# A change to a kernel

A Trainium2 kernel in raw Bass for eight cores. Each change is traced through the code before it is run; then its result is given, and at the end why.

## The inputs

From the reference program:

~~~python
kernel_name = 'mk_seq_postln_d1_jaxref_2048_fbcebd'
def setup_inputs(seed: int = 0):
    np.random.seed(seed)
    _w = jnp.asarray
    def _L0_attn_setup():
        import jax, jax.numpy as jnp
        import numpy as np
        D_MODEL = 2048
        N_HEADS = 16
        HEAD_DIM = D_MODEL // N_HEADS
        NEG_BIG = -1e+30
        key = jax.random.key(seed)
        ks = jax.random.split(key, 9)
        B, T = (2, 2048)
        s_in = 1.0 / np.sqrt(D_MODEL)
        s_hd = 1.0 / np.sqrt(D_MODEL)
        return {'q_input': jax.random.normal(ks[0], (B, T, D_MODEL), dtype=jnp.float32), 'Wq': jax.random.normal(ks[1], (D_MODEL, D_MODEL), dtype=jnp.float32) * s_in, 'bq': jnp.zeros((D_MODEL,), dtype=jnp.float32), 'Wk': jax.random.normal(ks[2], (HEAD_DIM, D_MODEL), dtype=jnp.float32) * s_in, 'bk': jnp.zeros((HEAD_DIM,), dtype=jnp.float32), 'Wv': jax.random.normal(ks[3], (HEAD_DIM, D_MODEL), dtype=jnp.float32) * s_in, 'bv': jnp.zeros((HEAD_DIM,), dtype=jnp.float32), 'Wo': jax.random.normal(ks[4], (D_MODEL, D_MODEL), dtype=jnp.float32) * s_hd, 'bo': jnp.zeros((D_MODEL,), dtype=jnp.float32)}
    _L0_attn_in = _L0_attn_setup()
    def _L0_ffn_setup():
        import jax, jax.numpy as jnp
        import numpy as np
        B, S, D, H = (4, 2048, 2048, 8192)
        def fwht(x):
            orig_shape = x.shape
            n = orig_shape[-1]
            x = x.reshape(-1, n)
            h = 1
            while h < n:
                xb = x.reshape(-1, n // (2 * h), 2, h)
                a = xb[:, :, 0, :]
                b = xb[:, :, 1, :]
                x = jnp.stack([a + b, a - b], axis=2).reshape(-1, n)
                h *= 2
            scale = jnp.asarray(1.0 / np.sqrt(n), dtype=x.dtype)
            return (x * scale).reshape(orig_shape)
        key = jax.random.key(seed)
        kx, k1, k2, k3 = jax.random.split(key, 4)
        x = jax.random.normal(kx, (B, S, D), dtype=jnp.float32)
        W1 = jax.random.normal(k1, (H, D), dtype=jnp.float32) * (1.0 / np.sqrt(D))
        W2 = jax.random.normal(k2, (D, H), dtype=jnp.float32) * (1.0 / np.sqrt(H))
        W3 = jax.random.normal(k3, (H, D), dtype=jnp.float32) * (1.0 / np.sqrt(D))
        return {'x': x, 'W1': W1, 'W2': W2, 'W3': W3}
    _L0_ffn_in = _L0_ffn_setup()
    _d = {
        "L0_attn_q_input": _L0_attn_in["q_input"],
        "L0_attn_Wq": _L0_attn_in["Wq"],
        "L0_attn_bq": _L0_attn_in["bq"],
        "L0_attn_Wk": _L0_attn_in["Wk"],
        "L0_attn_bk": _L0_attn_in["bk"],
        "L0_attn_Wv": _L0_attn_in["Wv"],
        "L0_attn_bv": _L0_attn_in["bv"],
        "L0_attn_Wo": _L0_attn_in["Wo"],
        "L0_attn_bo": _L0_attn_in["bo"],
        "L0_ffn_W1": _L0_ffn_in["W1"],
        "L0_ffn_W2": _L0_ffn_in["W2"],
        "L0_ffn_W3": _L0_ffn_in["W3"],
    }
    _x0 = _d["L0_attn_q_input"]
    _d["L0_attn_q_input"] = jax.random.normal(jax.random.fold_in(jax.random.key(seed), 1), (2, 4096, 2048), dtype=_x0.dtype)
    del _x0
    return _d
~~~

## The kernel

This version passes the check below. Parts that the changes do not touch are left out, as marked.

~~~python
import contextlib
import numpy as np
import ml_dtypes
import concourse.bass as bass
import concourse.mybir as mybir
from concourse.alu_op_type import AluOpType as ALU
from concourse.bass_utils import run_bass_kernel_spmd
F32 = mybir.dt.float32
BF16 = mybir.dt.bfloat16
U8 = mybir.dt.uint8
AF = mybir.ActivationFunctionType
AX = mybir.AxisListType
B, T, D, HN, HD, HF = 2, 4096, 2048, 16, 128, 8192
DC = D // 128
J = 8
NG = 4
SC = float(1.0 / np.sqrt(128.0))
FW = float(1.0 / np.sqrt(8192.0))
EPS_LN = 1.0e-5
def build_program():
    nc = bass.Bass("TRN2", target_bir_lowering=False)
    XBT = nc.dram_tensor("XBT", [D, T], BF16, kind="ExternalInput")
    XW = nc.dram_tensor("XW", [128, DC * 1536], BF16, kind="ExternalInput")
    XOWN = nc.dram_tensor("XOWN", [1024, D], F32, kind="ExternalInput")
    WQH = nc.dram_tensor("WQH", [12, 128, DC * 128], BF16, kind="ExternalInput")
    WKS = nc.dram_tensor("WKS", [128, DC * 128], BF16, kind="ExternalInput")
    WVS = nc.dram_tensor("WVS", [128, DC * 128], BF16, kind="ExternalInput")
    WOS = nc.dram_tensor("WOS", [4, 128, 16 * 512], BF16, kind="ExternalInput")
    W1S = nc.dram_tensor("W1S", [64, 128, DC * 128], BF16, kind="ExternalInput")
    W3S = nc.dram_tensor("W3S", [64, 128, DC * 128], BF16, kind="ExternalInput")
    W2S = nc.dram_tensor("W2S", [4, 32, 128, 1024], BF16, kind="ExternalInput")
    BQC = nc.dram_tensor("BQC", [128, 16], F32, kind="ExternalInput")
    BKC = nc.dram_tensor("BKC", [128, 1], F32, kind="ExternalInput")
    BVR = nc.dram_tensor("BVR", [128, 128], F32, kind="ExternalInput")
    BOR = nc.dram_tensor("BOR", [128, D], F32, kind="ExternalInput")
    CONSTI = nc.dram_tensor("CONSTI", [128, 256], BF16, kind="ExternalInput")
    MASKI = nc.dram_tensor("MASKI", [128, 128], BF16, kind="ExternalInput")
    EPSI = nc.dram_tensor("EPSI", [128, 2], F32, kind="ExternalInput")
    OUT = nc.dram_tensor("OUT", [J, 128, D], F32, kind="ExternalOutput")
    X1D = nc.dram_tensor("X1D", [J, 128, D], F32)
    stack = contextlib.ExitStack()
    with stack:
        ent = stack.enter_context
        def sem(name):
            return ent(nc.semaphore(name))
        GA = ent(nc.sbuf_tensor("GA", [128, 209920], U8))
        CB = ent(nc.sbuf_tensor("CB", [128, 256], BF16))
        BQ = ent(nc.sbuf_tensor("BQ", [128, 16], F32))
        BK = ent(nc.sbuf_tensor("BK", [128, 1], F32))
        BVB = ent(nc.sbuf_tensor("BVB", [128, 128], F32))
        RS = ent(nc.sbuf_tensor("RS", [128, 16], F32))
        LNS = ent(nc.sbuf_tensor("LNS", [128, 256], F32))
        EPSB = ent(nc.sbuf_tensor("EPSB", [128, 2], F32))
        PS = ent(nc.psum_tensor("PS", [128, 4096], F32))
        pb = [PS[:, i * 512:i * 512 + 512] for i in range(8)]
        dCB = sem("dCB")
        dMask = sem("dMask")
# ... lines 58 to 63 left out
        dWV = sem("dWV")
        dXW = [sem("dXW%d" % i) for i in range(16)]
        dWQH = [sem("dWQH%d" % i) for i in range(6)]
        dXTB = [sem("dXTB%d" % i) for i in range(3)]
        dR = [sem("dR%d" % i) for i in range(8)]
        dWO = [sem("dWO%d" % i) for i in range(4)]
        dAT = [sem("dAT%d" % i) for i in range(2)]
        dX1T = sem("dX1T")
        dW1 = [sem("dW1%d" % i) for i in range(3)]
        dW3 = [sem("dW3%d" % i) for i in range(3)]
        dX1W = sem("dX1W")
        dX1R = sem("dX1R")
        dW2 = [sem("dW2%d" % i) for i in range(16)]
        dOUT = [sem("dOUT%d" % i) for i in range(8)]
        dOUTR = [sem("dOUTR%d" % i) for i in range(4)]
        tK = sem("tK")
        tV = sem("tV")
        tQ = sem("tQ")
        tQK = sem("tQK")
        tAV = sem("tAV")
        tAT = sem("tAT")
        tO = sem("tO")
        tG = sem("tG")
        tL = sem("tL")
        tH = sem("tH")
        tW2 = sem("tW2")
        tDend = sem("tDend")
        vQ = sem("vQ")
        vV = sem("vV")
        vInit = sem("vInit")
        vSum = sem("vSum")
        vRec = sem("vRec")
        vAN = sem("vAN")
        vAT = sem("vAT")
        vO = sem("vO")
        vBN = sem("vBN")
        vAggr = sem("vAggr")
        vNM = sem("vNM")
        vHM = sem("vHM")
        vX1 = sem("vX1")
        vBf = sem("vBf")
        vLast = sem("vLast")
        vD = sem("vD")
        vBN2 = sem("vBN2")
        vAggr2 = sem("vAggr2")
        vNB2 = sem("vNB2")
        vNM2 = sem("vNM2")
        sK = sem("sK")
        sQ = sem("sQ")
        sE = sem("sE")
        sLn = sem("sLn")
        sRs = sem("sRs")
        sSil = sem("sSil")
        sHid = sem("sHid")
        sLn2 = sem("sLn2")
        sRs2 = sem("sRs2")
        sNM2 = sem("sNM2")
        pMask = sem("pMask")
        pBO = sem("pBO")
        block = ent(nc.Block())
        GB = GA.bitcast(BF16)
        GF = GA.bitcast(F32)
        def vb(off, n):
            return GB[:, off // 2: off // 2 + n]
        def vf(off, n):
            return GF[:, off // 4: off // 4 + n]
        O_R = 0
        O_WO = 65536
        O_B = 131072
        O_C = 163840
        O_KT = 163840
        O_VP = 172032
        O_MASK = 180736
        O_PB = 181248
        O_AN = 191488
        O_BO = 197632
        O_XTM = 205824
        O_XTB = 0
        O_WK = 49152
        O_WQ = 57344
        O_XW = 81920
        R = vf(O_R, J * D)
        kT = vb(O_KT, 4096)
        VW = 136
        vP = vb(O_VP, 32 * VW)
        vP3 = vP.rearrange("p (s x) -> p s x", x=VW)
        maskP = vb(O_MASK, 128)
        NP = 10
        pbuf = [vb(O_PB + i * 1024, 512) for i in range(NP)]
        attn = [vb(O_AN + i * 1024, 512) for i in range(2)]
        bo = vf(O_BO, 2048)
        x1tm = vb(O_XTM, 2048)
        q5 = vb(O_B, DC * 1024).rearrange("p (k g x h) -> p k g x h", k=J, g=NG, h=4)
        q4r = vb(O_B, DC * 1024).rearrange("p (k g x) -> p k g x", k=J, g=NG)
        x1T4 = vb(O_B, DC * 1024).rearrange("p (k c x) -> p k c x", k=J, c=DC)
# ... lines 159 to 163 left out
        xw3 = vb(O_XW, DC * 1536).rearrange("p (c x) -> p c x", c=DC)
        w1b = [vb(O_C + i * 4096, 2048) for i in range(3)]
        w3b = [vb(O_C + 12288 + i * 4096, 2048) for i in range(3)]
        O_SIL = O_C + 24576
# ... lines 168 to 171 left out
        O_SPARE = O_SIL + 14336
        O_W2 = O_SIL + 16384
        NW2 = 16
        w2b = [vb(o, 1024) for o in
               [O_W2, O_W2 + 2048]
               + [O_C + sl * 4096 + o for sl in (1, 2, 0) for o in (0, 2048, 12288, 14336)]
               + [O_SIL, O_SIL + 2048]]
        O_HID = [(O_WO, O_R), (O_WO + 32768, O_R + 32768)]
        def hid_off(t, th):
            return O_HID[th][t // 32] + t % 32 * 1024
        def sum_off(i, th):
            return O_HID[th][0] + i * 2048
        def diff_off(i, th):
            if i > 0:
                return O_HID[th][1] + (i - 1) * 2048
            return O_SPARE if th == 0 else O_HID[0][1] + 15 * 2048
        def out_tile(m_at, th):
            i, r = m_at // 4, m_at % 4
            return (sum_off(i, th) if r < 2 else diff_off(i, th)) + r % 2 * 1024
        O_X1 = [O_B + k * 8192 for k in range(4)] + [O_WO + k * 8192 for k in range(4)]
        x1 = [vf(o, 2048) for o in O_X1]
        IDN = CB[:, 0:128]
        H128 = CB[:, 128:256]
        NU = J * NG
        def n_exp(k, g):
            return NG * 4 * (k * (k + 1) // 2) + g * 4 * (k + 1)
        tiles = [(k, g, it) for k in range(J) for g in range(NG) for it in range(4 * (k + 1))]
        NT = len(tiles)
        def score_bank(n):
            return (0, 1, 7)[n % 3]
        def p_tile(n):
            return pbuf[n % NP]
        def quarter_of(k, it):
            return max(0, it - 4 * k)
        def n_diag(k, g, it):
            return 4 * (k * NG + g) + it - 4 * k + 1
        def av_bank(u):
            return 2 + 2 * (u % 2)
        NL = 12
# ... lines 211 to 214 left out
        def use_of(n):
            t, th = units[n]
            return t if t < 64 - NL or th == 0 else t + NL
        def last_unit(use):
            return max(n for n in range(128) if use_of(n) == use)
        def g_bank(n):
            return (2, 4, 0, 6)[n % 4]
        LAG = 3
        UT = 2 * NG
        def turn_at(u):
            return 3 if u < NG else 5
        def kv_at(blk, v, i):
            t = 1 + 7 * (blk - 6) + 3 * v
            return t + (3 * i // 64 if v else 3 * i // 16)
        def o_from(k):
            return 26 + 78 * k
        def o_at(k, i):
            if k < J - 2:
                return o_from(k) + 70 * i // 64 + 2 * (i // 16)
            return o_from(k) + 74 * i // 32 + 2 * (i // 16) if i < 32 else NT
        def o_bank(k, oc):
            if k < J - 2:
                return 6
            return (6, 6, 6, 0)[oc] if k == J - 2 else (1, 7, 6, 0)[oc]
        def rstd_at(k):
            return o_from(k) + 78
        def norm_at(k):
            return o_from(k) + 80
        def bo_at(nn):
            k, g, it = tiles[nn]
            if k == 1 and it in (1, 2):
                return 2 * g + it - 1
            if k in (3, 4) and it in (1, 3, 5, 7) and 4 * (k - 3) + g < 6:
                return 8 + 4 * (4 * (k - 3) + g) + it // 2
            return None
        def q_bank(h):
            return 2 * h if h < 4 else 2 * (h % 2)
        def k_bank(blk):
            return 6 if blk >= 6 else 4 + 2 * (blk % 2)
        def v_bank(blk):
            return 6 if blk >= 6 else 5 + 2 * (blk % 2)
        def row_stats(k):
            return LNS[:, k * 32:k * 32 + 32]
        def d_bank(ps_, tt):
            return (0, 1, 6, 7)[tt] if ps_ % 2 else 2 + tt
        def heads(t):
            return t.rearrange("p (h x) -> p h x", h=4)
        def tensor(e):
            def mm(out, lhsT, rhs, start, stop, tp=None):
                if tp is None:
                    return e.matmul(out, lhsT, rhs, start=start, stop=stop,
                                    skip_group_check=True)
                return e.matmul(out, lhsT, rhs, start=start, stop=stop,
                                skip_group_check=True, tile_position=tp)
            def q_mm(h, c, w):
                for th in range(2):
                    m = mm(pb[q_bank(h) + th][:], w, xw3[:, c, th * 512:th * 512 + 512],
                           c == 0, c == DC - 1)
                if c == DC - 1:
                    m.then_inc(tQ, 1)
            def q_head(h):
                e.wait_ge(dWQH[(h - 4) % 6], 16 * ((h - 4) // 6 + 1))
                e.wait_ge(sQ, h - 3 if h < 6 else h - 1)
                e.wait_ge(vQ, h - 3 if h < 6 else h - 1)
                for c in range(DC):
                    q_mm(h, c, wqh[(h - 4) % 6][:, c * 128:c * 128 + 128])
            def k_mm(blk, c):
                m = mm(pb[k_bank(blk)][:], wkB[:, c * 128:c * 128 + 128],
                       xtb[blk % 3][:, c * 512:c * 512 + 512], c == 0, c == DC - 1)
                if c == DC - 1:
                    m.then_inc(tK, 1)
            def v_mm(blk, i):
                kt, c = i // 16, i % 16
                m = mm(pb[v_bank(blk)][:, kt * 128:kt * 128 + 128],
                       xtb[blk % 3][:, c * 512 + kt * 128:c * 512 + kt * 128 + 128],
                       wvB[:, c * 128:c * 128 + 128], c == 0, c == DC - 1)
                if i == 63:
                    m.then_inc(tV, 1)
            def kv_block(blk):
                if blk == 0:
# ... lines 295 to 297 left out
                    e.wait_ge(vQ, 4)
                elif blk >= 2:
                    e.wait_ge(sK, blk - 1)
                    e.wait_ge(vV, blk - 1)
                e.wait_ge(dXTB[blk % 3], 16 * (blk // 3 + 1))
                for c in range(DC):
                    k_mm(blk, c)
                for i in range(64):
                    v_mm(blk, i)
            for c in range(DC):
                e.wait_ge(dXW[c], 16)
                for h in range(4):
                    q_mm(h, c, xw3[:, c, 1024 + h * 128:1024 + h * 128 + 128])
            for h in (4, 5, 6):
                q_head(h)
            for blk in range(4):
                kv_block(blk)
                q_head(7 + blk)
            q_head(11)
            kv_block(4)
            for h in (12, 13, 14, 15):
                q_head(h)
            kv_block(5)
            def turn(u):
                e.wait_ge(vAN, u + 1)
                for j in range(4):
                    m = mm(pb[av_bank(u)][:, j * 128:j * 128 + 128],
                           attn[u % 2][:, j * 128:j * 128 + 128], IDN, True, True)
                m.then_inc(tAT, 1)
            def av(k, g, it):
                u = k * NG + g
                nn = n_exp(k, g) + it
                if it == 0 and u >= 2:
                    e.wait_ge(vAT if u - 2 < UT else vAN, u - 1)
                if it == 0 and g == 0:
                    e.wait_ge(vV, k + 1)
                q0 = quarter_of(k, it)
                if it < 4 * k:
                    e.wait_ge(sE, nn + 1)
                else:
                    e.wait_ge(pMask, n_diag(k, g, it))
                for j in range(q0, 4):
                    o = av_bank(u) * 512 + j * 256
                    m = mm(PS[:, o:o + 129], p_tile(nn)[:, j * 128:j * 128 + 128],
                           vP3[:, it, 0:129], it == 0 and j % 2 == 0, it == 4 * k + j)
                m.then_inc(tAV, 1)
            def o_mm(k, i):
# ... lines 345 to 389 left out
            for k in range(J):
                for g in range(NG):
                    u = k * NG + g
                    for it in range(4 * (k + 1)):
# ... lines 394 to 401 left out
                        mm(pb[score_bank(nn)][:, c0:512], kT[:, it * 128:it * 128 + 128],
                           q4r[:, k, g, c0:512], True, True).then_inc(tQK, 1)
                        if nn >= LAG:
                            av(*tiles[nn - LAG])
                        if 0 < u <= UT and it == turn_at(u):
                            turn(u - 1)
                        beside(nn)
# ... lines 409 to 413 left out
            def chain(n, w, bank):
                th = units[n][1]
                for c in range(DC):
                    m = mm(pb[bank][:], w[:, c * 128:c * 128 + 128],
                           x1T4[:, 4 * th:4 * th + 4, c, :], c == 0, c == DC - 1)
                return m
            def h128(n):
                e.wait_ge(vHM, n + 1)
                mm(pb[g_bank(n)][:], H128, hbuf[n % 2], True, True).then_inc(tH, 1)
            for n in range(128):
                if n == 0:
                    e.wait_ge(dX1T, 64)
                elif n == 2:
                    e.wait_ge(dX1T, 128)
                    e.wait_ge(vO, 32)
                elif n >= 4:
                    e.wait_ge(sHid, n - 3)
                w = use_of(n)
                e.wait_ge(dW1[w % 3], 16 * (w // 3 + 1))
                chain(n, w1b[w % 3], g_bank(n)).then_inc(tG, 1)
                if n > 0:
                    h128(n - 1)
                if n >= 4:
                    e.wait_ge(vHM, n - 3)
                e.wait_ge(dW3[w % 3], 16 * (w // 3 + 1))
                chain(n, w3b[w % 3], g_bank(n) + 1).then_inc(tL, 1)
            def down(ps_, i, tt):
                th, pair = ps_ // 4, 32 * ps_ + i // 2
                if ps_ % 4 == 0 and tt == 0 and i % 4 == 0:
                    e.wait_ge(vLast, 16 * th + i // 4 + 1)
                e.wait_ge(dW2[pair % NW2], 16 * (pair // NW2 + 1))
                if i == 0 and ps_ > 1:
                    e.wait_ge(vD, 4 * (ps_ - 2) + tt + 1)
                d = mm(pb[d_bank(ps_, tt)][:], vb(out_tile(i, th) + tt * 256, 128),
                       w2b[pair % NW2][:, i % 2 * 512:i % 2 * 512 + 512], i == 0, i == 63)
                if tt == 3 and i % 2 == 1:
                    d.then_inc(tW2, 1)
                elif i == 63:
                    d.then_inc(tDend, 1)
            e.wait_ge(sHid, 126)
            e.wait_ge(vHM, 126)
            for ps_ in range(8):
                last = 16 if ps_ == 7 else 4
                if ps_ == 1:
                    e.wait_ge(sHid, 128)
                for i in range(64 - last):
                    for tt in range(4):
                        down(ps_, i, tt)
                    if ps_ == 0 and i == 1:
                        h128(127)
                for tt in range(4):
                    for i in range(64 - last, 64):
                        down(ps_, i, tt)
        def vector(e):
            e.memset(vP3[:, :, 128:129], 1.0).then_inc(vInit, 1)
            def q_out(h):
                e.wait_ge(tQ, h + 1)
                e.tensor_scalar_add(q5[:, 4:8, h // 4, :, h % 4], heads(pb[q_bank(h) + 1]),
                                    BQ[:, h:h + 1]).then_inc(vQ, 1)
            def v_out(blk):
                e.wait_ge(tV, blk + 1)
                e.tensor_add(vP3[:, 4 * blk:4 * blk + 4, 0:128], heads(pb[v_bank(blk)]),
                             BVB[:].unsqueeze(1).to_broadcast([128, 4, 128])).then_inc(vV, 1)
            e.wait_ge(dBQ, 16)
# ... lines 478 to 488 left out
            def divide(u):
                ps = PS[:, av_bank(u) * 512:av_bank(u) * 512 + 1024].rearrange("p (h x) -> p h x", h=4)
                rs = RS[:, (u % 2) * 8:(u % 2) * 8 + 4]
                rec = RS[:, (u % 2) * 8 + 4:(u % 2) * 8 + 8]
                e.wait_ge(tAV, n_exp(*divmod(u + 1, NG)))
                e.tensor_scalar_add(rs, ps[:, :, 128], 1e-30).then_inc(vSum, 1)
                e.wait_ge(vSum, u + 1)
                e.reciprocal(rec, rs).then_inc(vRec, 1)
                e.wait_ge(vRec, u + 1)
                if 2 <= u < UT + 2:
                    e.wait_ge(tAT, u - 1)
                elif u >= UT + 2:
                    e.wait_ge(dAT[u % 2], 16 * ((u - UT) // 2))
                e.tensor_mul(heads(attn[u % 2]), ps[:, :, 0:128],
                             rec.unsqueeze(2).to_broadcast([128, 4, 128])).then_inc(vAN, 1)
            def turned(u):
                k, g = u // NG, u % NG
                e.wait_ge(tAT, u + 1)
                e.tensor_copy(q4r[:, k, g, :], pb[av_bank(u)][:]).then_inc(vAT, 1)
            def o_out(k, oc):
                r = R[:, k * 2048 + oc * 512:k * 2048 + oc * 512 + 512]
                st = row_stats(k)
                e.wait_ge(pBO, 4 * k + oc + 1)
                e.wait_ge(tO, 4 * k + oc + 1)
                e.tensor_add(r, pb[o_bank(k, oc)][:], r).then_inc(vO, 1)
                e.wait_ge(vO, 4 * k + oc + 1)
                e.bn_stats(st[:, oc * 6:oc * 6 + 6], r).then_inc(vBN, 1)
                if oc == 3:
                    e.wait_ge(vBN, 4 * k + 4)
                    e.bn_aggr(st[:, 24:26], st[:, 0:24]).then_inc(vAggr, 1)
            def norm(k):
                st = row_stats(k)
                e.wait_ge(sRs, k + 1)
                e.wait_ge(dX1T, 16 * k)
                e.tensor_scalar(x1tm, R[:, k * 2048:k * 2048 + 2048], st[:, 24:25], st[:, 27:28],
                                op0=ALU.subtract, op1=ALU.mult).then_inc(vNM, 1)
            def beside(nn):
                for blk in (6, 7):
                    if kv_at(blk, 1, 63) == nn:
                        v_out(blk)
                for k in range(J - 1):
                    for oc in range(4):
                        if o_at(k, 16 * oc + 15) == nn:
                            o_out(k, oc)
                    if k < J - 2 and norm_at(k) == nn:
                        norm(k)
# ... lines 535 to 551 left out
            def residual(k):
                st = row_stats(k)
                r = R[:, k * 2048:k * 2048 + 2048]
                e.wait_ge(vNM, k + 1)
                e.tensor_scalar(r, r, st[:, 24:25], st[:, 27:28],
                                op0=ALU.subtract, op1=ALU.mult).then_inc(vX1, 1)
            done = 0
            def eight(i, th, q):
# ... lines 560 to 562 left out
                X = bfX.rearrange("p (t x) -> p t x", t=8)
                Xp = bfX.rearrange("p (a b x) -> p a b x", a=2, b=2)
                Yp = bfY.rearrange("p (a b x) -> p a b x", a=2, b=2)
                Y = bfY.rearrange("p (t x) -> p t x", t=8)
# ... lines 567 to 579 left out
            def four(h, j, th):
                nonlocal done
                v = vb(O_HID[th][h], 16384).rearrange("p (a j x) -> p a j x", a=4, j=8)[:, :, j, :]
                X = bfX.rearrange("p (a x) -> p a x", a=4)
                for q in range(2):
# ... lines 585 to 591 left out
                    done += 4
            def two(i, th):
                nonlocal done
                a = vb(sum_off(i, th), 1024)
                b = vb(O_HID[th][1] + i * 2048, 1024)
                e.wait_ge(vBf, done)
                if 16 * th + i > 0:
                    e.wait_ge(vLast, 16 * th + i)
                e.tensor_sub(vb(diff_off(i, th), 1024), a, b).then_inc(vBf, 1)
                e.tensor_add(a, a, b).then_inc(vLast, 1)
                done += 1
            def transform(n):
                i, r = n // 16 - 1, n % 16
                if 0 <= i < 6 and r < 8:
                    eight(i, r // 4, r % 4)
                elif 108 <= n < 112:
                    eight(6, 0, n - 108)
                elif 72 <= n < 80:
                    four(0, n - 72, 0)
                elif 88 <= n < 96:
                    four(0, n - 88, 1)
                elif n == 116:
                    eight(7, 0, 0)
                    eight(7, 0, 1)
                elif n in (117, 118):
                    eight(7, 0, n - 115)
                elif 119 <= n < 127:
                    four(1, n - 119, 0)
            for n in range(128):
                if n >= 2:
                    e.wait_ge(tH, n - 1)
                e.wait_ge(sSil, n + 1)
                e.wait_ge(tL, n + 1)
                e.tensor_mul(hbuf[n % 2], silu[n % 2], pb[g_bank(n) + 1][:]).then_inc(vHM, 1)
                if 2 <= n < 10:
                    residual(n - 2)
                transform(n)
            def quarter(ps_, tt):
                k, dq = 4 * (ps_ // 4) + tt, ps_ % 4
                if tt < 3:
                    e.wait_ge(tDend, 3 * ps_ + tt + 1)
                else:
                    e.wait_ge(tW2, 32 * (ps_ + 1))
                if dq == 0 and tt == 0:
                    e.wait_ge(dX1R, 64 * (ps_ // 4 + 1))
                r = x1[k][:, dq * 512:dq * 512 + 512]
                e.tensor_add(r, pb[d_bank(ps_, tt)][:], r).then_inc(vD, 1)
                e.wait_ge(vD, 4 * ps_ + tt + 1)
                e.bn_stats(row_stats(k)[:, dq * 6:dq * 6 + 6], r).then_inc(vBN2, 1)
            def normalise(k):
                st = row_stats(k)
                x = x1[k][:, 1024:2048]
                e.wait_ge(vBN2, 16 * (k // 4) + 12 + k % 4 + 1)
                e.bn_aggr(st[:, 24:26], st[:, 0:24]).then_inc(vAggr2, 1)
                e.wait_ge(sRs2, k + 1)
                e.wait_ge(vAggr2, k + 1)
                e.tensor_scalar(st[:, 28:29], st[:, 24:25], st[:, 27:28], -1.0,
                                op0=ALU.mult, op1=ALU.mult).then_inc(vNB2, 1)
                e.tensor_scalar(x, x, st[:, 24:25], st[:, 27:28],
                                op0=ALU.subtract, op1=ALU.mult).then_inc(vNM2, 1)
            for i in range(16):
                two(i, 0)
            for i in (6, 7):
                for q in range(4):
                    eight(i, 1, q)
            for ps_ in range(8):
                for tt in range(4):
                    quarter(ps_, tt)
                    if ps_ == 3 or ps_ == 7:
                        normalise(4 * (ps_ // 4) + tt)
                if ps_ == 0:
                    for j in range(8):
                        four(1, j, 1)
                elif ps_ == 1:
                    for i in range(16):
                        two(i, 1)
        def scalar(e):
            def q_out(h):
                e.wait_ge(tQ, h + 1)
                e.activation(q5[:, 0:4, h // 4, :, h % 4], heads(pb[q_bank(h)]), AF.Identity,
                             bias=BQ[:, h:h + 1]).then_inc(sQ, 1)
            def k_out(blk):
                e.wait_ge(tK, blk + 1)
                e.activation(kT[:, blk * 512:blk * 512 + 512], pb[k_bank(blk)][:], AF.Identity,
                             bias=BK[:]).then_inc(sK, 1)
            e.wait_ge(dBQ, 16)
            for h in range(7):
# ... lines 679 to 690 left out
            def rstd(k):
                st = row_stats(k)
                e.wait_ge(vAggr, k + 1)
                e.activation(st[:, 26:27], st[:, 25:26], AF.Ln, bias=EPSB[:, 1:2]).then_inc(sLn, 1)
                e.wait_ge(sLn, k + 1)
                e.activation(st[:, 27:28], st[:, 26:27], AF.Exp, scale=-0.5).then_inc(sRs, 1)
            e.wait_ge(dEPS, 16)
            for k in range(J):
                for g in range(NG):
                    u = k * NG + g
                    for it in range(4 * (k + 1)):
                        nn = n_exp(k, g) + it
                        c0 = 128 * quarter_of(k, it)
                        e.wait_ge(tQK, nn + 1)
                        if nn >= NP:
                            e.wait_ge(tAV, nn - NP + 1)
                        e.activation(p_tile(nn)[:, c0:512], pb[score_bank(nn)][:, c0:512], AF.Exp,
                                     scale=SC).then_inc(sE, 1)
                        for blk in (6, 7):
                            if kv_at(blk, 0, 15) == nn:
# ... lines 711 to 716 left out
            def hid_out(n):
                t, th = units[n]
                e.wait_ge(tH, n + 1)
                if (t, th) == (32, 0):
                    e.wait_ge(dX1W, 128)
                e.activation(vb(hid_off(t, th), 512), pb[g_bank(n)][:], AF.Identity,
                             scale=FW).then_inc(sHid, 1)
            for n in range(128):
                e.wait_ge(tG, n + 1)
                if n >= 2:
                    e.wait_ge(vHM, n - 1)
                e.activation(silu[n % 2], pb[g_bank(n)][:], AF.Silu).then_inc(sSil, 1)
                if n > 0:
                    hid_out(n - 1)
            def normalise(k):
                st = row_stats(k)
                x = x1[k][:, 0:1024]
                e.wait_ge(vAggr2, k + 1)
                e.activation(st[:, 26:27], st[:, 25:26], AF.Ln, bias=EPSB[:, 1:2]).then_inc(sLn2, 1)
                e.wait_ge(sLn2, k + 1)
                e.activation(st[:, 27:28], st[:, 26:27], AF.Exp, scale=-0.5).then_inc(sRs2, 1)
                e.wait_ge(sRs2, k + 1)
                e.wait_ge(vNB2, k + 1)
                e.activation(x, x, AF.Identity, bias=st[:, 28:29],
                             scale=st[:, 27:28]).then_inc(sNM2, 1)
            hid_out(127)
            for k in range(8):
                normalise(k)
        def gpsimd(e):
            e.dma_start(BQ[:], BQC[:]).then_inc(dBQ, 16)
            e.dma_start(BK[:], BKC[:]).then_inc(dBK, 16)
            e.dma_start(BVB[:], BVR[:]).then_inc(dBV, 16)
            e.dma_start(maskP, MASKI[:]).then_inc(dMask, 16)
            e.dma_start(EPSB[:], EPSI[:]).then_inc(dEPS, 16)
            e.dma_start(CB[:], CONSTI[:]).then_inc(dCB, 16)
            e.wait_ge(dXW[12], 16)
            for h in range(4, 16):
                if h >= 7:
                    e.wait_ge(tQ, h - 3)
                e.dma_start(wqh[(h - 4) % 6], WQH[h - 4]).then_inc(dWQH[(h - 4) % 6], 16)
            e.dma_start(bo, BOR[:]).then_inc(dBO, 16)
            e.wait_ge(dBO, 16)
            def r_load(k):
                e.dma_start(R[:, k * 2048:k * 2048 + 2048],
                            XOWN[k * 128:k * 128 + 128, :]).then_inc(dR[k], 16)
            e.wait_ge(dMask, 16)
            e.wait_ge(tV, 6)
            r_load(0)
            r_load(1)
            for nn in range(NT):
                k, g, it = tiles[nn]
                if nn == 16:
                    e.wait_ge(tV, 8)
                    for kr in range(2, 8):
                        r_load(kr)
                if it >= 4 * k:
                    q0 = 128 * quarter_of(k, it)
                    p = p_tile(nn)[:, q0:q0 + 128]
                    e.wait_ge(sE, nn + 1)
                    e.tensor_tensor(p, p, maskP, op=ALU.mult).then_inc(pMask, 1)
                if bo_at(nn) is not None:
                    kr, oc = bo_at(nn) // 4, bo_at(nn) % 4
                    r = R[:, kr * 2048 + oc * 512:kr * 2048 + oc * 512 + 512]
                    if oc == 0:
                        e.wait_ge(dR[kr], 16)
                    e.tensor_add(r, r, bo[:, oc * 512:oc * 512 + 512]).then_inc(pBO, 1)
            for k in range(8):
                e.wait_ge(vX1, k + 1)
                e.dma_start(X1D[k], R[:, k * 2048:k * 2048 + 2048]).then_inc(dX1W, 16)
            e.wait_ge(dX1W, 128)
            e.wait_ge(tL, 128)
            for k in range(4):
                e.dma_start(x1[k], X1D[k]).then_inc(dX1R, 16)
            e.wait_ge(dX1R, 64)
            e.wait_ge(tW2, 128)
            for k in range(4, 8):
                e.dma_start(x1[k], X1D[k]).then_inc(dX1R, 16)
            for k in range(4):
                e.wait_ge(sNM2, k + 1)
                e.wait_ge(vNM2, k + 1)
                e.dma_start(OUT[k], x1[k]).then_inc(dOUT[k], 16)
            for k in range(4, 8):
                e.wait_ge(sNM2, k + 1)
                e.dma_start(OUT[k][:, 0:1024], x1[k][:, 0:1024]).then_inc(dOUT[k], 16)
            for k in range(8):
                e.wait_ge(dOUT[k], 16)
        def sync(e):
            for c in range(DC):
                e.dma_start(xw3[:, c, :], XW[:, c * 1536:c * 1536 + 1536]).then_inc(dXW[c], 16)
            e.dma_start(wkB, WKS[:]).then_inc(dWK, 16)
            e.dma_start(wvB, WVS[:]).then_inc(dWV, 16)
            for blk in range(8):
                if blk >= 3:
                    e.wait_ge(tV, blk - 2)
                src = XBT.rearrange("(c p) s -> p c s", p=128)[:, :, blk * 512:blk * 512 + 512]
                e.dma_start(xtb[blk % 3].rearrange("p (c s) -> p c s", c=16), src
                            ).then_inc(dXTB[blk % 3], 16)
            for u in range(UT, NU):
                e.wait_ge(vAN, u + 1)
                e.dma_start_transpose(q4r[:, u // NG, u % NG, :].rearrange("p (j x) -> p j x", j=4),
                                      attn[u % 2]).then_inc(dAT[u % 2], 16)
                for k in range(J - 2):
                    if n_exp(*divmod(u + 1, NG)) <= norm_at(k) < n_exp(*divmod(u + 2, NG)):
                        e.wait_ge(vNM, k + 1)
                        e.dma_start_transpose(x1T4[:, k], x1tm).then_inc(dX1T, 16)
            def w_load(use):
                e.dma_start(w1b[use % 3], W1S[wuse[use]]).then_inc(dW1[use % 3], 16)
                e.dma_start(w3b[use % 3], W3S[wuse[use]]).then_inc(dW3[use % 3], 16)
            e.wait_ge(tAV, NT)
            e.wait_ge(dAT[1], 16 * (NU - UT) // 2)
            w_load(0)
            w_load(1)
            for k in range(J - 2, J):
                e.wait_ge(vNM, k + 1)
                e.dma_start_transpose(x1T4[:, k], x1tm).then_inc(dX1T, 16)
            w_load(2)
            def w2_load(pair):
                dq, mp = (pair // 32) % 4, pair % 32
                e.dma_start(w2b[pair % NW2], W2S[dq, mp]).then_inc(dW2[pair % NW2], 16)
            for use in range(3, 52 + 24):
                n = last_unit(use - 3)
                e.wait_ge(tG, n + 1)
                e.dma_start(w1b[use % 3], W1S[wuse[use]]).then_inc(dW1[use % 3], 16)
                e.wait_ge(tL, n + 1)
                e.dma_start(w3b[use % 3], W3S[wuse[use]]).then_inc(dW3[use % 3], 16)
                if use == 70:
                    w2_load(0)
                    w2_load(1)
            for use in range(73, 76):
                e.wait_ge(tL, last_unit(use) + 1)
                for pair in range(4 * (use - 73) + 2, 4 * (use - 73) + 6):
                    w2_load(pair)
            e.wait_ge(vHM, 128)
            for pair in range(14, NW2):
                w2_load(pair)
            for pair in range(NW2, 256):
                e.wait_ge(tW2, pair - NW2 + 1)
                w2_load(pair)
            for k in range(4, 8):
                e.wait_ge(vNM2, k + 1)
                e.dma_start(OUT[k][:, 1024:2048],
                            x1[k][:, 1024:2048]).then_inc(dOUTR[k - 4], 16)
            for k in range(4):
                e.wait_ge(dOUTR[k], 16)
        block.tensor(tensor)
        block.vector(vector)
        block.scalar(scalar)
        block.gpsimd(gpsimd)
        block.sync(sync)
    return nc
def _host_inputs(inputs):
    f32 = np.float32
    x = np.asarray(inputs["L0_attn_q_input"], f32)
# ... lines 870 to 880 left out
    C = np.ascontiguousarray
    bfc = ml_dtypes.bfloat16
    WQS = C(Wq[:512].reshape(512, 16, 128).transpose(2, 1, 0)).astype(bfc)
    WQH = C(Wq[512:].reshape(12, 128, 16, 128).transpose(0, 3, 2, 1)).reshape(12, 128, 2048).astype(bfc)
    WOS = C(Wo.reshape(4, 512, 16, 128).transpose(0, 3, 2, 1)).reshape(4, 128, 16 * 512).astype(bfc)
    WKS = C(Wk.reshape(128, 16, 128).transpose(2, 1, 0)).reshape(128, 16 * 128).astype(bfc)
    WVS = C(Wv.reshape(128, 16, 128).transpose(2, 1, 0)).reshape(128, 16 * 128).astype(bfc)
# ... lines 888 to 897 left out
    CONST = np.zeros((128, 256), dtype=bf)
    CONST[:, 0:128] = np.eye(128, dtype=bf)
    def hadamard(n):
        M = np.array([[1.0]], dtype=np.float32)
        while M.shape[0] < n:
            M = np.block([[M, M], [M, -M]])
        return M
# ... lines 905 to 909 left out
    for core in range(8):
# ... lines 911 to 928 left out
def kernel(**inputs):
    in_maps = _host_inputs(inputs)
    nc = build_program()
    res = run_bass_kernel_spmd(nc, in_maps, core_ids=list(range(8)))
    out = np.empty((B, T, D), dtype=np.float32)
    for core in range(8):
        b, r = core // 4, core % 4
        o = np.asarray(res.results[core]["OUT"])
        out[b].reshape(8, 4, 4, 32, D)[:, :, r] = o.reshape(8, 4, 32, D)
    return out
~~~

## The check

Each version is built for the chip and then run in the instruction-level simulator with its race detector on. The run must end, and the outputs must be finite and agree with the reference within bounds. A version can fail by a data race, a semaphore race, a deadlock, NaN or inf, wrong values, a read of memory that it has not written, or a refusal by the build. The simulator fills memory that was never written with NaN and refuses most reads of bytes that still belong to an earlier tile.

## Change 1, to the kernel above

~~~diff
--- before.py
+++ after.py
@@ -74,8 +74,8 @@
         dX1W = sem("dX1W")
         dX1R = sem("dX1R")
         dW2 = [sem("dW2%d" % i) for i in range(16)]
-        dOUT = [sem("dOUT%d" % i) for i in range(8)]
-        dOUTR = [sem("dOUTR%d" % i) for i in range(4)]
+        dOUTL = sem("dOUTL")
+        dOUTR = sem("dOUTR")
         tK = sem("tK")
         tV = sem("tV")
         tQ = sem("tQ")
@@ -90,6 +90,7 @@
         tDend = sem("tDend")
         vQ = sem("vQ")
         vV = sem("vV")
+        vWarm = sem("vWarm")
         vInit = sem("vInit")
         vSum = sem("vSum")
         vRec = sem("vRec")
@@ -106,7 +107,7 @@
         vD = sem("vD")
         vBN2 = sem("vBN2")
         vAggr2 = sem("vAggr2")
-        vNB2 = sem("vNB2")
+        vNeg2 = sem("vNeg2")
         vNM2 = sem("vNM2")
         sK = sem("sK")
         sQ = sem("sQ")
@@ -117,6 +118,7 @@
         sHid = sem("sHid")
         sLn2 = sem("sLn2")
         sRs2 = sem("sRs2")
+        sNB2 = sem("sNB2")
         sNM2 = sem("sNM2")
         pMask = sem("pMask")
         pBO = sem("pBO")
@@ -257,6 +259,9 @@
             return LNS[:, k * 32:k * 32 + 32]
         def d_bank(ps_, tt):
             return (0, 1, 6, 7)[tt] if ps_ % 2 else 2 + tt
+        ACOLS = 640
+        def pieces(k):
+            return [(640, 2048)] if k < 7 else [(640, 1344), (1344, 2048)]
         def heads(t):
             return t.rearrange("p (h x) -> p h x", h=4)
         def tensor(e):
@@ -304,9 +309,17 @@
                     k_mm(blk, c)
                 for i in range(64):
                     v_mm(blk, i)
-            for c in range(DC):
+            e.wait_ge(vWarm, 1)
+            for i in range(6):
+                mm(pb[0][:], pbuf[0][:, 0:128], pbuf[0], True, True)
+            for c in range(DC - 2):
                 e.wait_ge(dXW[c], 16)
                 for h in range(4):
+                    q_mm(h, c, xw3[:, c, 1024 + h * 128:1024 + h * 128 + 128])
+            e.wait_ge(dXW[DC - 2], 16)
+            e.wait_ge(dXW[DC - 1], 16)
+            for h in range(4):
+                for c in (DC - 2, DC - 1):
                     q_mm(h, c, xw3[:, c, 1024 + h * 128:1024 + h * 128 + 128])
             for h in (4, 5, 6):
                 q_head(h)
@@ -437,34 +450,38 @@
                     e.wait_ge(vHM, n - 3)
                 e.wait_ge(dW3[w % 3], 16 * (w // 3 + 1))
                 chain(n, w3b[w % 3], g_bank(n) + 1).then_inc(tL, 1)
-            def down(ps_, i, tt):
+            def down(ps_, i, tt, c0=0, c1=512):
                 th, pair = ps_ // 4, 32 * ps_ + i // 2
                 if ps_ % 4 == 0 and tt == 0 and i % 4 == 0:
                     e.wait_ge(vLast, 16 * th + i // 4 + 1)
                 e.wait_ge(dW2[pair % NW2], 16 * (pair // NW2 + 1))
                 if i == 0 and ps_ > 1:
                     e.wait_ge(vD, 4 * (ps_ - 2) + tt + 1)
-                d = mm(pb[d_bank(ps_, tt)][:], vb(out_tile(i, th) + tt * 256, 128),
-                       w2b[pair % NW2][:, i % 2 * 512:i % 2 * 512 + 512], i == 0, i == 63)
-                if tt == 3 and i % 2 == 1:
+                d = mm(pb[d_bank(ps_, tt)][:, c0:c1], vb(out_tile(i, th) + tt * 256, 128),
+                       w2b[pair % NW2][:, i % 2 * 512 + c0:i % 2 * 512 + c1], i == 0, i == 63)
+                if c1 == 512 and tt == 3 and i % 2 == 1:
                     d.then_inc(tW2, 1)
                 elif i == 63:
                     d.then_inc(tDend, 1)
             e.wait_ge(sHid, 126)
             e.wait_ge(vHM, 126)
             for ps_ in range(8):
-                last = 16 if ps_ == 7 else 4
+                last = 24 if ps_ == 7 else 4
                 if ps_ == 1:
                     e.wait_ge(sHid, 128)
                 for i in range(64 - last):
                     for tt in range(4):
                         down(ps_, i, tt)
-                    if ps_ == 0 and i == 1:
+                    if ps_ == 0 and i == 7:
                         h128(127)
-                for tt in range(4):
+                for tt in range(4 if ps_ < 7 else 3):
                     for i in range(64 - last, 64):
                         down(ps_, i, tt)
+            for c0 in (0, 256):
+                for i in range(64 - last, 64):
+                    down(7, i, 3, c0, c0 + 256)
         def vector(e):
+            e.memset(vf(O_PB, 256), 0.0).then_inc(vWarm, 1)
             e.memset(vP3[:, :, 128:129], 1.0).then_inc(vInit, 1)
             def q_out(h):
                 e.wait_ge(tQ, h + 1)
@@ -620,36 +637,51 @@
             for n in range(128):
                 if n >= 2:
                     e.wait_ge(tH, n - 1)
+                if n == 127:
+                    two(0, 0)
+                    two(1, 0)
                 e.wait_ge(sSil, n + 1)
                 e.wait_ge(tL, n + 1)
                 e.tensor_mul(hbuf[n % 2], silu[n % 2], pb[g_bank(n) + 1][:]).then_inc(vHM, 1)
                 if 2 <= n < 10:
                     residual(n - 2)
                 transform(n)
+            def add_stats(ps_, tt, c0, c1, nth, into):
+                k, dq = 4 * (ps_ // 4) + tt, ps_ % 4
+                r = x1[k][:, dq * 512 + c0:dq * 512 + c1]
+                e.tensor_add(r, pb[d_bank(ps_, tt)][:, c0:c1], r).then_inc(vD, 1)
+                e.wait_ge(vD, nth)
+                e.bn_stats(into, r).then_inc(vBN2, 1)
+            def stats2(k, i):
+                return row_stats(k if k < 7 else 0)[:, 6 * i:6 * i + 6]
             def quarter(ps_, tt):
-                k, dq = 4 * (ps_ // 4) + tt, ps_ % 4
                 if tt < 3:
                     e.wait_ge(tDend, 3 * ps_ + tt + 1)
+                elif ps_ < 7:
+                    e.wait_ge(tW2, 32 * (ps_ + 1))
+                if ps_ % 4 == 0 and tt == 0:
+                    e.wait_ge(dX1R, 64 * (ps_ // 4 + 1))
+                if (ps_, tt) == (7, 3):
+                    e.wait_ge(tDend, 25)
+                    add_stats(7, 3, 0, 256, 32, stats2(7, 3))
+                    e.wait_ge(tW2, 256)
+                    add_stats(7, 3, 256, 512, 33, stats2(7, 4))
                 else:
-                    e.wait_ge(tW2, 32 * (ps_ + 1))
-                if dq == 0 and tt == 0:
-                    e.wait_ge(dX1R, 64 * (ps_ // 4 + 1))
-                r = x1[k][:, dq * 512:dq * 512 + 512]
-                e.tensor_add(r, pb[d_bank(ps_, tt)][:], r).then_inc(vD, 1)
-                e.wait_ge(vD, 4 * ps_ + tt + 1)
-                e.bn_stats(row_stats(k)[:, dq * 6:dq * 6 + 6], r).then_inc(vBN2, 1)
+                    add_stats(ps_, tt, 0, 512, 4 * ps_ + tt + 1,
+                              stats2(4 * (ps_ // 4) + tt, ps_ % 4))
             def normalise(k):
                 st = row_stats(k)
-                x = x1[k][:, 1024:2048]
-                e.wait_ge(vBN2, 16 * (k // 4) + 12 + k % 4 + 1)
-                e.bn_aggr(st[:, 24:26], st[:, 0:24]).then_inc(vAggr2, 1)
+                all_stats = st[:, 0:24] if k < 7 else row_stats(0)[:, 0:30]
+                e.wait_ge(vBN2, 16 * (k // 4) + 12 + k % 4 + 1 + (k == 7))
+                e.bn_aggr(st[:, 24:26], all_stats).then_inc(vAggr2, 1)
+                e.wait_ge(vAggr2, k + 1)
+                e.tensor_scalar_mul(st[:, 28:29], st[:, 24:25], -1.0).then_inc(vNeg2, 1)
                 e.wait_ge(sRs2, k + 1)
-                e.wait_ge(vAggr2, k + 1)
-                e.tensor_scalar(st[:, 28:29], st[:, 24:25], st[:, 27:28], -1.0,
-                                op0=ALU.mult, op1=ALU.mult).then_inc(vNB2, 1)
-                e.tensor_scalar(x, x, st[:, 24:25], st[:, 27:28],
-                                op0=ALU.subtract, op1=ALU.mult).then_inc(vNM2, 1)
-            for i in range(16):
+                for c0, c1 in pieces(k):
+                    x = x1[k][:, c0:c1]
+                    e.tensor_scalar(x, x, st[:, 24:25], st[:, 27:28],
+                                    op0=ALU.subtract, op1=ALU.mult).then_inc(vNM2, 1)
+            for i in range(2, 16):
                 two(i, 0)
             for i in (6, 7):
                 for q in range(4):
@@ -730,18 +762,24 @@
                     hid_out(n - 1)
             def normalise(k):
                 st = row_stats(k)
-                x = x1[k][:, 0:1024]
+                x = x1[k][:, 0:ACOLS]
                 e.wait_ge(vAggr2, k + 1)
                 e.activation(st[:, 26:27], st[:, 25:26], AF.Ln, bias=EPSB[:, 1:2]).then_inc(sLn2, 1)
                 e.wait_ge(sLn2, k + 1)
                 e.activation(st[:, 27:28], st[:, 26:27], AF.Exp, scale=-0.5).then_inc(sRs2, 1)
                 e.wait_ge(sRs2, k + 1)
-                e.wait_ge(vNB2, k + 1)
-                e.activation(x, x, AF.Identity, bias=st[:, 28:29],
+                e.wait_ge(vNeg2, k + 1)
+                e.activation(st[:, 29:30], st[:, 28:29], AF.Identity,
+                             scale=st[:, 27:28]).then_inc(sNB2, 1)
+                e.wait_ge(sNB2, k + 1)
+                e.activation(x, x, AF.Identity, bias=st[:, 29:30],
                              scale=st[:, 27:28]).then_inc(sNM2, 1)
+                e.wait_ge(sNM2, k + 1)
+                e.dma_start(OUT[k][:, 0:ACOLS], x).then_inc(dOUTL, 16)
             hid_out(127)
             for k in range(8):
                 normalise(k)
+            e.wait_ge(dOUTL, 16 * 8)
         def gpsimd(e):
             e.dma_start(BQ[:], BQC[:]).then_inc(dBQ, 16)
             e.dma_start(BK[:], BKC[:]).then_inc(dBK, 16)
@@ -791,15 +829,6 @@
             e.wait_ge(tW2, 128)
             for k in range(4, 8):
                 e.dma_start(x1[k], X1D[k]).then_inc(dX1R, 16)
-            for k in range(4):
-                e.wait_ge(sNM2, k + 1)
-                e.wait_ge(vNM2, k + 1)
-                e.dma_start(OUT[k], x1[k]).then_inc(dOUT[k], 16)
-            for k in range(4, 8):
-                e.wait_ge(sNM2, k + 1)
-                e.dma_start(OUT[k][:, 0:1024], x1[k][:, 0:1024]).then_inc(dOUT[k], 16)
-            for k in range(8):
-                e.wait_ge(dOUT[k], 16)
         def sync(e):
             for c in range(DC):
                 e.dma_start(xw3[:, c, :], XW[:, c * 1536:c * 1536 + 1536]).then_inc(dXW[c], 16)
@@ -849,15 +878,19 @@
             e.wait_ge(vHM, 128)
             for pair in range(14, NW2):
                 w2_load(pair)
+            def store(k):
+                for i, (c0, c1) in enumerate(pieces(k)):
+                    e.wait_ge(vNM2, k + i + 1)
+                    e.dma_start(OUT[k][:, c0:c1], x1[k][:, c0:c1]).then_inc(dOUTR, 16)
             for pair in range(NW2, 256):
                 e.wait_ge(tW2, pair - NW2 + 1)
                 w2_load(pair)
+                if pair == 176:
+                    for k in range(4):
+                        store(k)
             for k in range(4, 8):
-                e.wait_ge(vNM2, k + 1)
-                e.dma_start(OUT[k][:, 1024:2048],
-                            x1[k][:, 1024:2048]).then_inc(dOUTR[k - 4], 16)
-            for k in range(4):
-                e.wait_ge(dOUTR[k], 16)
+                store(k)
+            e.wait_ge(dOUTR, 16 * 9)
         block.tensor(tensor)
         block.vector(vector)
         block.scalar(scalar)
~~~

### Trace

1. The hunks in order.
- Semaphores: `dOUT`/`dOUTR` lists become single `dOUTL`, `dOUTR`. `vWarm` and `sNB2` are new, and `vNB2` becomes `vNeg2`.
- `ACOLS = 640` and `pieces(k)` split each output row.
- PE start: six warm matmuls into bank 0, and the last two `c` steps run per head.
- `down` gains `c0, c1`. Pass 7 has `last = 24`, and its tt=3 tail runs in two column halves of bank 7. `h128(127)` moves from i=1 to i=7.
- Vector: a memset of `vf(O_PB, 256)`. `two(0,0)` and `two(1,0)` move into n=127. `quarter` and `normalise` are rewritten, with `stats2` and five stat groups for k=7.
- Scalar: its own negative-mean product and its own stores.
- GpSimd: stores and final waits removed.
- Sync: `store(k)` at pair 176 and at the end.

2. Warm-up. `vf(O_PB, 256)` is bytes 181248..182272, and `pbuf[0]` is 512 bf16 at the same bytes, so every byte read is zeroed. PE waits `vWarm >= 1`. Does the later Exp into `pbuf[0]` race with the warm reads? Scalar waits `tQK >= 1`, set by a much later matmul, and the Trainium skill's "TensorE: Matmul & The Clock Gate" page says MATMULs start and complete in order. Bank 0 is then restarted by head 0 at c=0. Closed.

3. Query reorder. Heads 0..3 run c=0..13, then each head runs 14 and 15 after both `dXW` waits. `tQ` rises 1, 2, 3, 4, in head order, on the th=1 matmul. A drain of banks 0 and 1 overlaps PE on banks 2 and 3, which are different banks. Closed.

4. Moved `two`. At n=127 Vector has finished `transform(126)`, which is `four(1, 7, 0)`. `two(0,0)` reads tiles 0, 1, 32, 33 and `two(1,0)` reads 2, 3, 34, 35; the `four(0, j, 0)` and `four(1, j, 0)` calls all come before. `e.wait_ge(vBf, done)` covers completion. The bodies of `eight` and `four` are partly left out, but the order of `done` is unchanged, since `transform(127)` matches no branch. `diff_off(0,0)` is `O_SPARE`, bytes `O_SIL+14336`..`+16384`, just below pairs 0 and 1 at `O_W2`. `two(1,0)` overwrites the b operand of `two(0,0)` after `vLast >= 1`.

5. Can n=127 deadlock? PE at pass 0 needs `vLast` 1 at i=0 and 2 at i=4, both now given before the last multiply. After i=7 it waits `vHM >= 128`. That multiply needs `sSil` 128 and `tL` 128, both independent of pass 0. i=8 needs `vLast` 3, from `two(2,0)` after the multiply. `h128(127)` writes bank 6, pass 0 uses banks 2..5, and pass 1 waits `sHid >= 128`. No cycle.

6. Counts of pass 7. `tDend` reaches 21 after pass 6, then 22, 23, 24 for tt=0..2. The `c1=256` half adds one at i=63, giving 25, as `e.wait_ge(tDend, 25)` expects. `tW2`: 224 + 20 = 244 from i=0..39, then 12 from the second half, giving 256. Pair 255 is loaded after `tW2 >= 240`, reached during i<40. Pairs 244..255 occupy twelve of sixteen slots and are not reloaded. The counts close.

7. Accumulation in halves. The start flag is only on i=0, over all 512 columns, so the tail halves add on set bits. No flag is cleared between the halves, and the values are right.

8. Who touches bank 7 while the second half runs? `d_bank(7, 3)` is `(0, 1, 6, 7)[3]`, bank 7. PE issues 24 matmuls into `pb[7][:, 0:256]`, the last incrementing `tDend` to 25, and goes straight on to `down(7, i, 3, 256, 512)` for i=40..63. Its waits there are only `dW2`; the `vD` wait needs i==0 and the `vLast` wait needs ps_%4==0. Vector, released by `tDend` 25, runs `e.tensor_add(r, pb[d_bank(ps_, tt)][:, c0:c1], r)` on bank 7 columns 0..255. The columns are disjoint, but both engines work in one 2 KiB bank on all four quadrants. The Trainium skill's "PSUM — Partial Sum Buffer" page says such an access pair at once raises `PSUM_COLLISION`, disjoint columns included, and that guarding must go by bank × quadrant. The 24 matmuls of 256 columns follow with no wait on Vector, so nothing orders them against the read. No printed line closes this.

9. Does another semaphore hold PE? Vector may arrive late if `normalise(6)` delays it, but that is timing, not an order. `vD` 32 is waited by Vector alone. The pair remains unordered. The second read, columns 256..511, waits `tW2 >= 256`, after all PE writes, and is clean.

10. Stats for k=7. `stats2(7, i)` uses row 0 of `LNS`, and i=4 covers columns 24..29, which held row 0's mean, rstd and bias. Are Scalar's reads over? `normalise(6)` on Vector waits `sRs2 >= 7`, issued by Scalar after its `sNM2` wait for k=0. Vector's own reads are earlier in its queue, and its `vD` wait before that `bn_stats` covers them. `vBN2` totals 33 and k=7 waits 16+12+3+1+1=33. The groups hold 512, 512, 512, 256, 256 values; how `bn_aggr` weights them the Trainium skill does not say.

11. New normalise. Vector: `bn_aggr`, wait `vAggr2`, multiply by -1 into column 28 (`vNeg2`), then wait `sRs2`. Scalar: Ln, Exp, wait `vNeg2`, column 29 (`sNB2`), then wait before using it as bias. Neither side waits on a later step of the other. Columns 0..639 and 640..2047 are disjoint.

12. Stores. `vNM2` ends at 9, and `pieces(7)` waits 8 and 9. Nine sync stores give 144, and eight Scalar stores give 128 on `dOUTL`, each semaphore waited only at its total. Each Scalar store follows `sNM2 >= k+1`. At pair 176 sync waits `vNM2` up to 4. Those need pass 3 only, whose weights are loaded, and PE already has pairs through 176. No cycle. The GpSimd loads that remain are covered by Vector's `dX1R` waits.

13. Weighing. Counts, slots, row-0 reuse and stores close. The one open fault is bank 7 in the pass 7 tail: a Vector read of the left half beside TensorE writes of the right half, unordered. The forecast is a PSUM bank conflict reported as a race. The remaining chance is that the detector compares only bytes, in which case the version would pass.

Verdict before the run: it fails with a data race (chance of passing: 27 in 100).

### Result

The version failed with a data race.

~~~text
PsumBankConflict: PSUM bank conflict (core 0): DVE READ(PS) and the earlier PE WRITE(PS) both use PSUM bank 7, partitions 0-31, and nothing orders them: the earlier instruction is PE instruction #10682 and engine DVE is only synchronized with PE instructions through #10662.
Prior Instruction I-14824 :  PE Matmult out=[dt.float32@PS_set+3840:[[4096, 128], [1, 256]]] in=[dt.bfloat16@GA_set+89856:[[104960, 128], [1, 256]], dt.bfloat16@GA_set+30592:[[104960, 128], [1, 128]]] start_tensor_calc=False stop_tensor_calc=False tile_size=(128, 128) tile_position=(0, 0)  update:S[tW2]++1
Current Instruction I-17122 : DVE TensorTensor out=[dt.float32@GA_set+24064:[[52480, 128], [1, 256]]] in=[dt.float32@PS_set+3584:[[4096, 128], [1, 256]], dt.float32@GA_set+24064:[[52480, 128], [1, 256]]] op=AluOpType.add  update:S[vD]++1
~~~

## Trying a fix

Step 8 found this. PE #10682 writes bank 7's right half (`PS_set+3840`) and increments `tW2`; the `TensorTensor` reads its left half (`PS_set+3584`), synchronized only through #10662. The halves need separate banks throughout pass 7; making PE wait would remove the intended overlap.

~~~diff
--- before.py
+++ after.py
@@ -258,5 +258,7 @@
         def row_stats(k):
             return LNS[:, k * 32:k * 32 + 32]
-        def d_bank(ps_, tt):
+        def d_bank(ps_, tt, c0=0):
+            if c0:
+                return 2
             return (0, 1, 6, 7)[tt] if ps_ % 2 else 2 + tt
         ACOLS = 640
@@ -457,6 +459,6 @@
                 e.wait_ge(dW2[pair % NW2], 16 * (pair // NW2 + 1))
                 if i == 0 and ps_ > 1:
-                    e.wait_ge(vD, 4 * (ps_ - 2) + tt + 1)
-                d = mm(pb[d_bank(ps_, tt)][:, c0:c1], vb(out_tile(i, th) + tt * 256, 128),
+                    e.wait_ge(vD, 25 if c0 else 4 * (ps_ - 2) + tt + 1)
+                d = mm(pb[d_bank(ps_, tt, c0)][:, c0:c1], vb(out_tile(i, th) + tt * 256, 128),
                        w2b[pair % NW2][:, i % 2 * 512 + c0:i % 2 * 512 + c1], i == 0, i == 63)
                 if c1 == 512 and tt == 3 and i % 2 == 1:
@@ -471,6 +473,9 @@
                     e.wait_ge(sHid, 128)
                 for i in range(64 - last):
-                    for tt in range(4):
+                    for tt in range(4 if ps_ < 7 else 3):
                         down(ps_, i, tt)
+                    if ps_ == 7:
+                        down(7, i, 3, 0, 256)
+                        down(7, i, 3, 256, 512)
                     if ps_ == 0 and i == 7:
                         h128(127)
@@ -650,5 +655,5 @@
                 k, dq = 4 * (ps_ // 4) + tt, ps_ % 4
                 r = x1[k][:, dq * 512 + c0:dq * 512 + c1]
-                e.tensor_add(r, pb[d_bank(ps_, tt)][:, c0:c1], r).then_inc(vD, 1)
+                e.tensor_add(r, pb[d_bank(ps_, tt, c0)][:, c0:c1], r).then_inc(vD, 1)
                 e.wait_ge(vD, nth)
                 e.bn_stats(into, r).then_inc(vBN2, 1)
~~~

The right half now starts and ends in bank 2, so no PE write touches bank 7 after `tDend` 25. Pass 6's read of bank 2 is over at `vD` 25, which needs only `tDend` 19, already issued: no cycle. `tW2` still rises at odd i on the last reader of each pair, to 256. The remaining risk is a fault hidden behind this one, chiefly how `bn_aggr` weights five uneven groups. Chance of passing: 86 in 100.

The patched version passed the check.

In the patched run the detector reports no unordered bank access; the patched version was not run on a chip. The patch cures the fault. It gives up the full-width tt=3 matmuls of i=0..39 and adds one `vD` wait. "needs only `tDend` 19" is too narrow: `vD` 25 also needs Vector's 24 earlier adds, for which PE has waited just before. No run tested a hunk alone.

## Why change 1 failed

Engines must be ordered by PSUM bank × quadrant, so disjoint columns do not help; the PSUM page states this rule. It measured the collision on trn2 (status 1004, wrong reads), so on a chip the run can end with that error and wrong values when the two accesses overlap. In the passing kernel one full-width chain ended at `tW2` 256 before Vector read the bank.

The trace in hindsight. The forecast of the trace was right. Step 8 decided it, and step 9 rightly refused timing as an order. Recounted: `tDend` 21 + 3 + 1 = 25, `tW2` 224 + 20 + 12 = 256, `vBN2` and `vD` 28 + 3 + 2 = 33, stores 9 × 16 = 144. The result settles step 13's doubt whether the detector compares only bytes: it goes by bank. The patched version's pass also settles, in the simulator and within the check's bounds, step 10's doubt over `bn_aggr` with groups of 512 and 256, and the reuse of row 0. Step 4 leaned on the left-out bodies of `eight` and `four`, and said so.

To carry over. When an accumulation is split by columns so that Vector can drain one part early, check that the part TensorE still writes lies in another PSUM bank, and that this bank's earlier reader is waited for. In one bank the halves are safe only if a semaphore orders the read and the remaining writes, which gives up the overlap.
